# A change to a kernel

A Trainium2 kernel in raw Bass. Each change is traced through the code before it is run; then its result is given, and at the end why.

## The inputs

The reference program's inputs, by name, type and shape:

~~~text
L0_attn_x: float32 [4, 1024, 128]
L0_attn_c_attn_w: float32 [384, 128]
L0_attn_c_attn_b: float32 [384]
L0_attn_q2l_w: float32 [32, 8]
L0_attn_q2l_b: float32 [32]
L0_attn_kv2l_w: float32 [32, 8]
L0_attn_kv2l_b: float32 [32]
L0_attn_l2o_w: float32 [8, 32]
L0_attn_l2o_b: float32 [8]
L0_attn_wqk_w: float32 [32, 32]
L0_attn_wqk_b: float32 [32]
L0_attn_cproj_w: float32 [128, 128]
L0_attn_cproj_b: float32 [128]
L0_ffn_router_w: float32 [8, 128]
L0_ffn_w1: float32 [8, 128, 256]
L0_ffn_w2: float32 [8, 256, 128]
L0_c: float32 [4, 128]
L0_wmod: float32 [128, 768]
L1_attn_norm_w: float32 [128]
L1_attn_W1: float32 [128, 128]
L1_attn_W2: float32 [128, 128]
L1_attn_Wlast: float32 [128, 128]
L1_attn_conv_w: float32 [128, 3]
L1_attn_conv_b: float32 [128]
L1_attn_A: float32 [64]
L1_attn_Bw: float32 [64, 128]
L1_attn_Bb: float32 [64]
L1_attn_Cw: float32 [128, 64]
L1_attn_Cb: float32 [128]
L1_attn_Dw: float32 [128, 128]
L1_attn_Db: float32 [128]
L1_attn_dw: float32 [64, 128]
L1_attn_db: float32 [64]
L1_ffn_gate_weight: float32 [8, 128]
L1_ffn_W1: float32 [8, 128, 512]
L1_ffn_b1: float32 [8, 512]
L1_ffn_W2: float32 [8, 512, 128]
L1_ffn_b2: float32 [8, 128]
L1_ffn_Ws1: float32 [128, 512]
L1_ffn_bs1: float32 [512]
L1_ffn_Ws2: float32 [512, 128]
L1_ffn_bs2: float32 [128]
L1_c: float32 [4, 128]
L1_wmod: float32 [128, 768]
L2_attn_W_qkv: float32 [128, 3072]
L2_attn_W_out: float32 [1024, 128]
L2_ffn_W_fc: float32 [512, 128]
L2_ffn_W_proj: float32 [128, 512]
L2_c: float32 [4, 128]
L2_wmod: float32 [128, 768]
L3_attn_Wq: float32 [1024, 128]
L3_attn_Wk: float32 [256, 128]
L3_attn_Wv: float32 [256, 128]
L3_attn_Wo: float32 [128, 1024]
L3_ffn_weight: float32 [128, 128]
L3_ffn_aux_weight1: float32 [128, 128]
L3_ffn_aux_weight2: float32 [128, 128]
L3_ffn_bias: float32 [128]
L3_c: float32 [4, 128]
L3_wmod: float32 [128, 768]
~~~

## The kernel

This version passes the check below. Parts that the changes do not touch are left out, as marked.

~~~python
from contextlib import ExitStack
import numpy as np
import concourse.bass as bass
from concourse import mybir
F32, BF16, I32, U32, F32R = (mybir.dt.float32, mybir.dt.bfloat16, mybir.dt.int32, mybir.dt.uint32,
                             mybir.dt.float32r)
ALU, ACT, AX = mybir.AluOpType, mybir.ActivationFunctionType, mybir.AxisListType.X
ds = bass.ds
P = 128
B, T, C = 4, 1024, 128
NT = T // P
NTILES = B * NT
CHUNK = 512
NCH = T // CHUNK
LAYERS = 4
DEBUG = False
# ... lines 17 to 24 left out
class Ctx(dict):
    def __getattr__(self, name):
        return self[name]
def open_sb(nc, ctx, t, **shapes):
    for name, (shape, dt) in shapes.items():
        t[name] = ctx.enter_context(nc.sbuf_tensor(name, shape, dt))
def open_sems(nc, ctx, t, prefix, names):
    for n in names.split():
        t[n] = ctx.enter_context(nc.semaphore(prefix + n))
        t.finished.append(t[n])
# ... lines 35 to 38 left out
def await_loads(eng, t, names):
    for sem, count in {str(t.loads[n][0]): t.loads[n] for n in names.split()}.values():
        eng.wait_ge(sem, count)
APART = {}
def wait_apart(eng, sem, value):
# ... lines 44 to 55 stand in the diff
    ln_vector_scale(nc, dve, t, b)
def ln_vector_stats(nc, t, b):
    for j in range(NT):
        nc.vector.bn_stats(t.ln_st[:, j, :], t.x[:, ds(b * NT + j, 1), :]).then_inc(t.ln_stats, 1)
def ln_vector_aggregate(nc, dve, t, b):
    wait_apart(dve, t.ln_stats, b * NT + NT)
    for j in range(NT):
        nc.vector.bn_aggr(t.ln_mv[:, j, :], t.ln_st[:, j, :]).then_inc(t.ln_aggr, 1)
def ln_vector_scale(nc, dve, t, b):
    dve.wait_ge(t.ln_rstd, b + 1)
    for j in range(NT):
        nc.vector.tensor_scalar(t.xn[:, j, :], t.x[:, ds(b * NT + j, 1), :], t.ln_mv[:, j, 0:1],
                                t.ln_rs[:, j:j + 1], ALU.subtract, ALU.mult).then_inc(t.ln_xn, 1)
def ln_pool_rstd(nc, pool, t, b):
    wait_apart(pool, t.ln_aggr, b * NT + NT)
    nc.gpsimd.tensor_scalar(t.ln_ve[:, :], t.ln_mv[:, :, 1], LN_EPS, None, ALU.add).then_inc(t.ln_eps, 1)
    pool.wait_ge(t.ln_eps, b + 1)
    nc.gpsimd.tensor_tensor(t.ln_rs[:, :], t.ln_ve[:, :], t.minus_half[:, 0:NT], ALU.pow).then_inc(t.ln_rstd, 1)
# ... lines 74 to 77 left out
        mm = nc.tensor.transpose(t.ps_t[j // 4][:, (j % 4) * P:(j % 4 + 1) * P], t.xn[:, j, :], t.ident[:, :])
# ... lines 79 to 86 left out
def setup(nc, t, dram, weights):
    with ExitStack() as ctx:
        open_sb(nc, ctx, t, cT=([P, LAYERS * B], F32), sil=([P, LAYERS * B], F32),
                wmod=([P, LAYERS, 6 * C], F32), sil_rep=([P, LAYERS * B, P], F32),
                g_sign=([P, 2 * C], F32), g_abs=([P, 2 * C], F32))
        open_sems(nc, ctx, t, "setup_", "c_loaded wmod_loaded sil_done rep_done const_done id_zero id_done "
                  "mod_ps rows_ps mod_done sign_done abs_done rows_done")
        with nc.Block() as block:
            @block.sync
            def _(sp):
                sp.dma_start(t.cT[:, :], dram["cT"]).then_inc(t.c_loaded, 16)
                sp.dma_start(t.wmod[:, :, :], dram["wmod"].rearrange("l p n -> p l n")).then_inc(t.wmod_loaded, 16)
                sp.dma_start(t.x[:, :, :], dram["x"].rearrange("(n p) c -> p n c", p=P)).then_inc(t.x_loaded, 16)
                for name, dst, src in weights:
                    sp.dma_start(dst, src).then_inc(t.loads[name][0], 16)
                if DEBUG:
                    await_loads(sp, t, " ".join(name for name, _, _ in weights))
                    sp.wait_ge(t.x_loaded, 16)
# ... lines 105 to 116 left out
            def _(act):
                act.wait_ge(t.c_loaded, 16)
                nc.scalar.activation(t.sil[:, :], t.cT[:, :], ACT.Silu).then_inc(t.sil_done, 1)
# ... lines 120 to 140 left out
            def _(dve):
# ... lines 142 to 151 left out
                for n in range(LAYERS * B):
# ... lines 153 to 167 left out
                    dve.wait_ge(t.abs_done, n + 1)
# ... lines 169 to 175 stand in the diff
    UNITS_OF = [[unit for unit in UNIT_AT if n % shared == 0 or unit[0] == "q"] for n in range(B * groups)]
# ... lines 177 to 180 left out
    SLOTS = 4
# ... lines 182 to 187 left out
    NTC = len(turns)
# ... lines 189 to 195 stand in the diff
            "sc" + tag: ([P, SLOTS, H, T], F32), "pT" + tag: ([P, 2, NT * H, 2 * P], F32),
            "oT" + tag: ([P, groups * T], F32), "mask" + tag: ([P, CHUNK], F32),
            "low" + tag: ([P, SLOTS * H], F32), "low0" + tag: ([P, SLOTS * H], F32),
            "rsum" + tag: ([P, SLOTS * H], F32), "rinv" + tag: ([P, SLOTS * H], F32),
# ... lines 200 to 206 stand in the diff
        TURNED, VALUES, MISC = t.ps_t, t.ps_o[0], t.ps_o[1]
# ... lines 208 to 230 left out
        with nc.Block() as block:
            @block.sync
            def _(sp):
                sp.sem_inc(t.unit_done, 1)
# ... lines 235 to 240 stand in the diff
                pool.wait_ge(t.mask_zero, 1)
# ... lines 242 to 249 stand in the diff
                    n, kind, c = u
# ... lines 251 to 358 left out
            def _(dve):
# ... lines 360 to 399 left out
                def residual(b, i):
# ... lines 401 to 406 left out
                    dve.wait_ge(t.x_done, b * NT + (i + 1))
                def start():
                    dve.sem_inc(t.ev_done, EV0)
# ... lines 410 to 416 stand in the diff
                        unit(u, ps)
                    dve.wait_ge(t.mask_here, 1)
# ... lines 419 to 421 left out
                def group(n, g, side, first, last, next_b):
                    more = not last or next_b is not None
                    for s in range(NT):
# ... lines 425 to 438 left out
                        if next_b is not None and not last:
                            if s == 1:
                                ln_vector_stats(nc, t, next_b)
                            elif s == 2:
# ... lines 443 to 448 stand in the diff
                    take_output(n, groups - 1, PAIRS - 1)
# ... lines 450 to 505 left out
def compose_latent(nc, t):
    H = 4
    with ExitStack() as ctx:
        open_sb(nc, ctx, t, rep=([P, H + 1, P], F32))
        open_sems(nc, ctx, t, "lat_", "products_done rep_done bias_done rot_done sums_done const_ready")
        with nc.Block() as block:
# ... lines 512 to 541 left out
            def _(pe):
# ... lines 543 to 555 left out
                pe.wait_ge(t.loads["w_out0"][0], 1)
                nc.tensor.matmul(t.ps_o[1][:, 0:8], t.rot[:, :], t.lat_b[:, 0:8], start=True, stop=True)
                nc.tensor.matmul(t.ps_t[1][:, 0:C], t.rep[:, H, :], t.cprojT[:, :], start=True, stop=False)
# ... lines 559 to 565 stand in the diff
    UNITS_AT = {s: (2 * s - 4, 2 * s - 3) for s in range(2, NT)}
# ... lines 567 to 577 left out
    def split(s):
        tr = turns_of[s]
        cut = (len(tr) + 1) // 2
        return tr[:cut], UNITS_AT.get(s, ())[0:1], tr[cut:], UNITS_AT.get(s, ())[1:2]
    ring = []
    for s in range(NT):
        early, u0, late, u1 = split(s)
        ring += [("turn", c) for c in early] + [("unit", u) for u in u0] + [("turn", c) for c in late] + [("unit", u) for u in u1]
# ... lines 586 to 602 stand in the diff
        RING, VALUES = (t.ps_t[0], t.ps_t[1], t.ps_o[1]), t.ps_o[0]
# ... lines 604 to 636 left out
        with nc.Block() as block:
# ... lines 638 to 763 left out
            def _(dve):
# ... lines 765 to 800 left out
                def norm_ahead(b, c):
                    dve.wait_ge(t.ln_tr, b * NCH + (c + 1))
                    nc.vector.tensor_scalar(t.hT[:, c * CHUNK:(c + 1) * CHUNK], VALUES[:, :],
                                            t.modT[:, ds(b + CA * B, 1)], t.modT[:, ds(b + SA * B, 1)], ALU.mult, ALU.add)\
# ... lines 805 to 818 stand in the diff
                    dve.sem_inc(t.ev_done, EV0)
                    dve.sem_inc(t.pv_done, PV0)
                    dve.sem_inc(t.oR_done, OR0)
# ... lines 822 to 830 left out
                def group(n, g, side, first, last, next_b):
                    more = not last or next_b is not None
                    for s in range(NT):
# ... lines 834 to 851 left out
                        if next_b is not None and not last:
                            if s == 1:
                                ln_vector_stats(nc, t, next_b)
                            elif s == 2:
# ... lines 856 to 861 stand in the diff
# ... lines 862 to 923 left out
            def _(pool):
# ... lines 925 to 947 left out
                def group(n, g, side, first, last, next_b):
                    more = not last or next_b is not None
                    for s in range(NT):
# ... lines 951 to 954 left out
                        for u in UNITS_AT.get(s, ()) if more else ():
# ... lines 956 to 961 stand in the diff
def experts_tensor(nc, pe, t, b, w1, w2, hT, nf, units, extra=None, between=None, follows=False):
# ... lines 963 to 990 left out
def experts_scalar(nc, act, t, b, nf, units, func, bias, between=None, follows=False):
# ... lines 992 to 1001 left out
def experts_vector(nc, dve, t, b, units, weight, layer, ne, between=None):
# ... lines 1003 to 1024 left out
def ffn_residual(nc, dve, t, b, c, layer):
    k = b * NCH + (c + 1)
    nc.vector.tensor_tensor(t.acc[:, :, :], t.acc[:, :, :],
                            t.gate_rows[:, ds(b + layer * B, 1), C:2 * C].to_broadcast([P, 4, C]), ALU.mult)\
        .then_inc(t.gated_done, 1)
    dve.wait_ge(t.gated_done, k)
# ... lines 1031 to 1056 stand in the diff
                    pe.wait_ge(t.hT_ready, b * NCH + NCH)
# ... lines 1058 to 1061 left out
                def between(b):
                    def at(u):
                        if u == 4:
                            pe.wait_ge(t.lg_done, b)
                            ln_tensor_transpose(nc, pe, t, b)
                        elif u == 7:
                            route(b)
                    return at
# ... lines 1070 to 1078 left out
            def _(dve):
                def modulate(b):
                    ln_vector_modulate(nc, dve, t, b, 0, CB, SB,
                                       [t.f0_hT[:, b % 2, c * CHUNK:(c + 1) * CHUNK] for c in range(NCH)])
# ... lines 1083 to 1120 left out
                def between(b):
                    def at(u):
# ... lines 1123 to 1135 stand in the diff
                    act.wait_ge(t.step, b * STEP + 1)
                    nc.scalar.activation(t.eg[:, :], t.gap[:, :], ACT.Exp).then_inc(t.exp_done, 1)
                def between(b):
                    def at(u):
                        if u == 11:
                            gap_weight(b)
                    return at
                gap_weight(0)
                for b in range(B):
                    experts_scalar(nc, act, t, b, NF, units, ACT.Gelu, lambda e, f: 0.0,
# ... lines 1146 to 1157 stand in the diff
                s_w1=([P, 3, C], F32), s_w2=([P, C], F32), s_wl=([P, B, C], F32), s_negA=([P, 4], F32),
# ... lines 1159 to 1164 left out
        S, OO, TT = t.ps_s, t.ps_oo, t.ps_tt
        def half(a):
            return slice(a * H, (a + 1) * H)
        with nc.Block() as block:
            @block.scalar
            def _(act):
# ... lines 1171 to 1184 left out
                def normalise(b):
                    act.wait_ge(t.rr_done, b + 1)
                    if b:
# ... lines 1188 to 1194 stand in the diff
                        act.wait_ge(t.tr_done, 2 * b + c + 1)
# ... lines 1196 to 1251 left out
            def _(pool):
                await_loads(pool, t, "WlT")
                def deviation(b):
                    j = slice(b * NT, (b + 1) * NT)
                    pool.wait_ge(t.ln_aggr, (b + 1) * NT)
                    nc.gpsimd.tensor_scalar(t.s_ve[:, j], t.s_mv[:, j, 1], LN_EPS, None, ALU.add).then_inc(t.ln_eps, 1)
                    pool.wait_ge(t.ln_eps, b + 1)
                    nc.gpsimd.tensor_tensor(t.s_rs[:, j], t.s_ve[:, j], t.minus_half[:, 0:NT], ALU.pow).then_inc(t.ln_rstd, 1)
# ... lines 1260 to 1265 left out
                def modulate(b):
                    h = t.s_h[:, b * NT:(b + 1) * NT, :]
                    pool.wait_ge(t.ln_scaled, (b + 1) * NT)
                    nc.gpsimd.tensor_tensor(h, h, t.ca_rows[:, b:b + 1, :].to_broadcast([P, NT, C]), ALU.mult)\
                        .then_inc(t.scaled_p, 1)
                    pool.wait_ge(t.scaled_p, b - 1)
                    nc.gpsimd.tensor_tensor(h, h, t.sa_rows[:, b:b + 1, :].to_broadcast([P, NT, C]), ALU.add)\
                        .then_inc(t.h_p, 1)
                def carry(b):
# ... lines 1275 to 1277 left out
                    nc.gpsimd.tensor_tensor(h, h, t.gate_rows[:, b + B:b + B + 1, 0:C].to_broadcast([P, NT, C]), ALU.mult)\
# ... lines 1279 to 1285 stand in the diff
                root(0)
# ... lines 1287 to 1293 left out
                carry(1)
# ... lines 1295 to 1300 stand in the diff
                def columns(c):
                    return slice(c * CHUNK, (c + 1) * CHUNK)
                def turn(b):
                    if b == 2:
                        pe.wait_ge(t.bev_done, 1)
                    for j in range(NT):
                        if j % 4 == 0:
# ... lines 1308 to 1314 stand in the diff
                    if b:
# ... lines 1316 to 1389 left out
            def _(dve):
                await_loads(dve, t, "conv_rows norm_w Avec Cb Db W1T W2T")
                def statistics(b):
                    for r in range(b * NT, (b + 1) * NT):
                        nc.vector.bn_stats(t.s_st[:, r, :], t.x[:, r, :]).then_inc(t.ln_stats, 1)
                    dve.wait_ge(t.ln_stats, (b + 1) * NT)
                    for r in range(b * NT, (b + 1) * NT):
                        nc.vector.bn_aggr(t.s_mv[:, r, :], t.s_st[:, r, :]).then_inc(t.ln_aggr, 1)
                def scale(b):
                    dve.wait_ge(t.ln_rstd, b + 1)
                    for j in range(NT):
                        r = b * NT + j
                        nc.vector.tensor_scalar(t.s_h[:, r, :], t.x[:, r, :], t.s_mv[:, r, 0:1], t.s_rs[:, r:r + 1],
# ... lines 1403 to 1410 stand in the diff
                def negative_abs(p):
# ... lines 1412 to 1446 left out
                def residual(p):
                    for a in range(2):
                        b = 2 * p + a
                        x = t.x[:, b * NT:(b + 1) * NT, :]
                        dve.wait_ge(t.last_done, b + 1)
# ... lines 1452 to 1463 stand in the diff
                nc.vector.tensor_scalar(t.s_w2[:, :], t.W2T[:, :], t.norm_w[:, 0:1], None, ALU.mult).then_inc(t.w_done, 1)
                nc.vector.memset(t.s_xnT[:, :, 0:2], 0.0).then_inc(t.const_done, 1)
# ... lines 1466 to 1483 left out
                negative_abs(1)
# ... lines 1485 to 1494 stand in the diff
    NC = B * NCH
# ... lines 1496 to 1498 left out
    PIECES = 2 * NC * NF
# ... lines 1500 to 1505 stand in the diff
                cnt=([P, 2], F32), flag=([P, E8 * NTILES], F32), rank=([P, E8 * NTILES], F32),
# ... lines 1507 to 1511 left out
        with nc.Block("experts") as block:
# ... lines 1513 to 1626 left out
            def _(dve):
# ... lines 1628 to 1632 left out
                def modulate(b):
                    ln_vector_modulate(nc, dve, t, b, 1, CB, SB, [t.g_hT[:, b * T + c * CHUNK:b * T + (c + 1) * CHUNK]
                                                                  for c in range(NCH)])
                def scores(b):
# ... lines 1637 to 1643 stand in the diff
                        ln_vector_aggregate(nc, dve, t, b + 1)
# ... lines 1645 to 1715 left out
                for u, (c, e) in enumerate(units):
# ... lines 1717 to 1719 left out
                    for j in range(4):
                        k = 4 * c + j
                        if e > 1:
                            dve.wait_ge(t.acc_done, (u - 1) * 4 + (j + 1))
                        nc.vector.scalar_tensor_tensor(out=t.acc[:, j, :], in0=t.ps_y[u % 2][:, j * C:(j + 1) * C],
                                                       scalar=t.gate[:, k, e:e + 1], in1=t.acc[:, j, :],
# ... lines 1726 to 1731 stand in the diff
            def _(act):
# ... lines 1733 to 1750 left out
                experts_scalar(nc, act, t, 0, NF, units, ACT.Gelu_apprx_tanh,
# ... lines 1752 to 1770 stand in the diff
            @block.tensor
            def _(pe):
# ... lines 1773 to 1790 left out
                for b in range(B):
# ... lines 1792 to 1796 left out
                    for c in range(NCH):
# ... lines 1798 to 1803 stand in the diff
                    ln_scalar_modulate(nc, act, t, b, 2, CB, SB, [t.f2_hT[:, b % 2, c * CHUNK:(c + 1) * CHUNK] for c in range(NCH)])
# ... lines 1805 to 1812 stand in the diff
                            act.wait_ge(t.x_done, (b - 2) * NCH + (c + 1))
# ... lines 1814 to 1817 left out
            def _(dve):
# ... lines 1819 to 1840 left out
                def gate(b, c):
                    dve.wait_ge(t.fires, b * NCH * FIRES + (SEQ_STEPS - 1) * NCH + c + 1)
                    n = b + 2 * B
                    nc.vector.scalar_tensor_tensor(out=t.f2_s[:, c, :, :], in0=t.f2_s[:, c, :, :], scalar=1.0 / SEQ_STEPS,
                                                   in1=t.gate_rows[:, n:n + 1, C:2 * C].to_broadcast([P, 4, C]),
                                                   op0=ALU.mult, op1=ALU.mult).then_inc(t.gated_done, 1)
                def add(b, c):
# ... lines 1848 to 1860 stand in the diff
# ... lines 1861 to 1866 left out
# ... lines 1867 to 1887 stand in the diff
            def _(sp):
                for b in range(B):
                    sp.wait_ge(t.x_done, b * NCH + NCH)
                    sp.dma_start(out.rearrange("(b n p) c -> p b n c", p=P, n=NT)[:, ds(b, 1), :, :],
                                 t.x[:, ds(b * NT, NT), :].unsqueeze(1)).then_inc(t.stored, 16)
                sp.wait_ge(t.stored, 16 * B)
# ... lines 1894 to 1931 left out
            def _(dve):
# ... lines 1933 to 1938 left out
                def gate(b, c):
                    dve.wait_ge(t.tanh_done, b * NCH + (c + 1))
                    n = b + 3 * B
                    nc.vector.tensor_tensor(t.f3_o[:, c, :, :], t.f3_o[:, c, :, :],
                                            t.gate_rows[:, n:n + 1, C:2 * C].to_broadcast([P, 4, C]), ALU.mult).then_inc(t.gated_done, 1)
                def add(b, c):
# ... lines 1945 to 1951 stand in the diff
# ... lines 1952 to 1956 left out
                    for step in (gate, add):
                        for c in range(NCH):
# ... lines 1959 to 1965 stand in the diff
    ("gwT", [P, EXPERTS]), ("b1_cols", [P, 9 * 4]), ("b2_rows", [9, C]),
]
LATENT = [
    ("wqk_bd", [P, P]), ("wqk_b", [P, 1]), ("cos", [P, T]), ("sin", [P, T]),
]
FACTORS = [
# ... lines 1972 to 1975 left out
EXPERTS1 = [
    ("f1_w1", [P, 9, 512]), ("f1_w2", [P, 9, 4, C]),
    ("W1T", [P, C]), ("W2T", [P, C]), ("WlT", [P, C]), ("BwT", [P, 64]), ("CwT", [P, C]), ("DwT", [P, C]),
    ("dwT", [P, 64]), ("conv_rows", [P, 3 * C]), ("conv_b", [P, 1]), ("norm_w", [P, 1]), ("Avec", [P, 1]), ("Bb", [P, 1]),
    ("Cb", [P, 1]), ("Db", [P, 1]), ("db", [P, 1]),
]
# ... lines 1982 to 1986 left out
def open_weights(nc, ctx, t, dram, label, group):
    loads = []
    landed = ctx.enter_context(nc.semaphore(label + "_loaded"))
    t.finished.append(landed)
    for name, shape in group:
        open_sb(nc, ctx, t, **{name: (shape, F32)})
        t.loads[name] = (landed, 16 * len(group))
        dst = t[name]
        src = dram[name]
        if name in ROW_VECTORS:
# ... lines 1997 to 2023 stand in the diff
            loads += open_weights(nc, early, t, dram, "experts0", EXPERTS0)
            with ExitStack() as latent:
# ... lines 2026 to 2030 left out
                with ExitStack() as composing:
                    loads = open_weights(nc, composing, t, dram, "factors", FACTORS) + loads
# ... lines 2033 to 2063 stand in the diff
                def _(sp):
                    await_loads(sp, t, " ".join(name for name, _, _ in loads))
                    sp.dma_start(out.rearrange("(n p) c -> p n c", p=P), t.x[:, :, :]).then_inc(t.x_out, 16)
                    sp.wait_ge(t.x_out, 16)
# ... lines 2068 to 2138 left out
    dram = {k: nc.dram_tensor("in_" + k, list(v.shape), F32, kind="ExternalInput").ap() for k, v in arrays.items()}
# ... lines 2140 to 2149 left out
~~~

## The check

Each version is built for the chip and then run in the instruction-level simulator with its race detector on. The run must end, and the outputs must be finite and agree with the reference within bounds. A version can fail by a data race, a semaphore race, a deadlock, NaN or inf, wrong values, a read of memory that it has not written, or a refusal by the build. The simulator fills memory that was never written with NaN and refuses most reads of bytes that still belong to an earlier tile.

## Change 1, to the kernel above

~~~diff
--- before.py
+++ after.py
@@ -44,12 +44,19 @@
     eng.wait_ge(sem, value)
     eng.sem_inc(APART["sem"], 1)
 LN_SEMS = "ln_stats ln_aggr ln_eps ln_rstd ln_xn ln_tr hT_ready"
-def open_ln(nc, ctx, t, tag):
-    open_sb(nc, ctx, t, **{
-        "ln_st" + tag: ([P, NT, 6], F32), "ln_mv" + tag: ([P, NT, 2], F32), "ln_ve" + tag: ([P, NT], F32),
-        "ln_rs" + tag: ([P, NT], F32), "xn" + tag: ([P, NT, C], F32)})
-    for n in ("ln_st", "ln_mv", "ln_ve", "ln_rs", "xn"):
-        t[n] = t[n + tag]
+LN_TILES = "ln_st ln_mv ln_ve ln_rs xn"
+def open_norm(nc, ctx, t, prefix):
+    ahead = Ctx({n: t[n] for n in ("x", "minus_half", "finished") + tuple(LN_TILES.split())})
+    open_sems(nc, ctx, ahead, prefix, LN_SEMS)
+    return ahead
+def used_up(t, loads, stages, norm):
+    needed = [t.loads[n][0] for n in loads.split()] + [norm[s][n] for s in stages.split() for n in LN_SEMS.split()] + [t.x_out]
+    used = [sem for sem in t.finished if all(sem is not other for other in needed)]
+    t.finished[:] = needed
+    return used
+def adopt_norm(t, norm):
+    for n in LN_SEMS.split():
+        t[n] = norm[n]
 def ln_vector_normalise(nc, dve, t, b):
     ln_vector_stats(nc, t, b)
     ln_vector_aggregate(nc, dve, t, b)
@@ -169,7 +176,7 @@
                     nc.vector.scalar_tensor_tensor(out=t.gate_rows[:, n, :], in0=t.g_abs[:, :], scalar=0.25,
                                                    in1=t.g_sign[:, :], op0=ALU.max, op1=ALU.mult)\
                         .then_inc(t.rows_done, 1)
-def paired_attention(nc, t, layer, groups, w_dram, shared):
+def paired_attention(nc, t, layer, groups, w_dram, shared, norm, ahead, loads):
     H, D = 2, 64
     PAIRS = NT // 2
     UNIT_AT = {("k", 0): 2, ("q", 0): 3, ("v", 0): 4, ("k", 1): 5, ("q", 1): 6, ("v", 1): 7}
@@ -189,7 +196,7 @@
     def at(n, i):
         return (n, i) if i < NT else (n + 1, i - NT)
     with ExitStack() as ctx:
-        open_ln(nc, ctx, t, tag)
+        adopt_norm(t, norm)
         open_sb(nc, ctx, t, **{
             "hT" + tag: ([P, T], F32), "wbuf" + tag: ([P, 3 * C], F32),
             "qT" + tag: ([P, 2, T], F32), "kT" + tag: ([P, 2, T], F32), "vv" + tag: ([P, 2, NT, C], F32),
@@ -200,7 +207,7 @@
             "att_out" + tag: ([P, C], F32), "table_in" + tag: ([P, 1], F32)})
         for n in "hT wbuf qT kT vv sc pT oT mask low low0 rsum rinv att_out table_in".split():
             t[n] = t[n + tag]
-        open_sems(nc, ctx, t, f"att{layer}_", LN_SEMS + " w_here unit_done kq_read v_read table_here mask_zero mask_here "
+        open_sems(nc, ctx, t, f"att{layer}_", "w_here unit_done kq_read v_read table_here mask_zero mask_here "
                   "qk_done ev_done exp_done tr_done copied pv_done rinv_done norm_done o_done "
                   "out_done scaled_done x_done")
         SCORES = [[t.ps_s[slot][:, h * CHUNK:(h + 1) * CHUNK] for h in range(H)] for slot in range(2)]
@@ -235,6 +242,9 @@
                 for n in range(B * groups):
                     sp.wait_ge(t.unit_done, (MADE[last_unit(n - 1)] if n else 0) + 1)
                     sp.dma_start(t.wbuf[:, :], w_dram[n % groups, :, :]).then_inc(t.w_here, 16)
+                    if n == 0:
+                        for name, dst, src in loads:
+                            sp.dma_start(dst, src).then_inc(t.loads[name][0], 16)
             @block.gpsimd
             def _(pool):
                 nc.gpsimd.memset(t.mask[:, :], 0.0).then_inc(t.mask_zero, 1)
@@ -242,8 +252,9 @@
                 nc.gpsimd.affine_select(out=t.mask[:, CHUNK - P:CHUNK], in_=t.mask[:, CHUNK - P:CHUNK],
                                         compare_op=ALU.is_ge, fill=MASKED, base=0, pattern=[[-1, P]],
                                         channel_multiplier=1).then_inc(t.mask_here, 1)
-                with pool.Fori(0, B) as b:
+                for b in range(1, B):
                     ln_pool_rstd(nc, pool, t, b)
+                ln_pool_rstd(nc, pool, ahead, 0)
             @block.tensor
             def _(pe):
                 def unit(u, ps):
@@ -410,7 +421,6 @@
                     dve.sem_inc(t.o_done, O0)
                     dve.sem_inc(t.pv_done, PV0)
                     dve.sem_inc(t.scaled_done, SC0)
-                    ln_vector_normalise(nc, dve, t, 0)
                     ln_vector_modulate(nc, dve, t, 0, layer, CA, SA,
                                        [t.hT[:, c * CHUNK:(c + 1) * CHUNK] for c in range(NCH)])
                     for u, ps in first_units():
@@ -443,6 +453,13 @@
                                 ln_vector_aggregate(nc, dve, t, next_b)
                             elif s == 4:
                                 ln_vector_scale(nc, dve, t, next_b)
+                        elif n == B * groups - 2:
+                            if s == 1:
+                                ln_vector_stats(nc, ahead, 0)
+                            elif s == 2:
+                                ln_vector_aggregate(nc, dve, ahead, 0)
+                            elif s == 4:
+                                ln_vector_scale(nc, dve, ahead, 0)
                 def finish(b, next_b):
                     n = b * groups + (groups - 1)
                     take_output(n, groups - 1, PAIRS - 2)
@@ -559,7 +576,7 @@
                 for g in range(H):
                     mm = nc.tensor.matmul(t.ps_t[1][:, 0:C], t.rep[:, g, :], t.w_out[0][:, g, :], start=False, stop=(g == H - 1))
                 mm.then_inc(t.sums_done, 1)
-def latent_attention(nc, t):
+def latent_attention(nc, t, norm, ahead):
     H, D, G = 4, LATENT_DIM, 4
     UNITS = [(kind, c) for c in range(NCH) for kind in ("q", "rq", "k", "rk", "w", "v")]
     NU = len(UNITS)
@@ -586,17 +603,17 @@
     place = {entry: k for k, entry in enumerate(ring)}
     assert len(ring) % 3 == 0
     with ExitStack() as ctx:
-        open_ln(nc, ctx, t, tag)
+        adopt_norm(t, norm)
         open_sb(nc, ctx, t, **{
             "hT" + tag: ([P, T], F32), "qT" + tag: ([P, 2, T], F32), "kT" + tag: ([P, 2, T], F32),
             "vv" + tag: ([P, 2, NT, C], F32), "sc" + tag: ([P, H, ROOM * P], F32), "pT" + tag: ([P, NT * H, P], F32),
             "oT" + tag: ([P, G * T], F32), "mask" + tag: ([P, CHUNK], F32), "rope" + tag: ([P, 4, CHUNK], F32),
             "low" + tag: ([P, 4 * H], F32), "low0" + tag: ([P, 4 * H], F32),
-            "rsum" + tag: ([P, 4 * H], F32), "rinv" + tag: ([P, 2 * H], F32), "oR" + tag: ([P, 2, 2 * P], F32),
+            "rsum" + tag: ([P, 4 * H], F32), "rinv" + tag: ([P, 2 * H], F32), "oR" + tag: ([P, 2, 2 * P], F32), "att_out" + tag: ([P, C], F32),
             "table_in" + tag: ([P, 1], F32)})
-        for n in "hT qT kT vv sc pT oT mask rope low low0 rsum rinv oR table_in".split():
+        for n in "hT qT kT vv sc pT oT mask rope low low0 rsum rinv oR att_out table_in".split():
             t[n] = t[n + tag]
-        open_sems(nc, ctx, t, "att0_", LN_SEMS + " unit_done rope_read side_read rope_q rope_k table_here mask_zero mask_here "
+        open_sems(nc, ctx, t, "att0_", "unit_done rope_read side_read rope_q rope_k table_here mask_zero mask_here "
                   "qk_done ev_done exp_done tr_done copied pv_done rinv_done spread_done oR_done o_done "
                   "out_done biased_done scaled_done x_done")
         SCORES = [t.ps_s[h // 2][:, (h % 2) * CHUNK:(h % 2 + 1) * CHUNK] for h in range(H)]
@@ -805,14 +822,14 @@
                         .then_inc(t.hT_ready, 1)
                 def residual(b, i):
                     dve.wait_ge(t.out_done, b * NT + (i + 1))
-                    nc.vector.tensor_tensor(t.xn[:, 0, :], t.ps_o[i % 2][:, 0:C], t.out_b_rows[:, :], ALU.add)\
+                    nc.vector.tensor_tensor(t.att_out[:, :], t.ps_o[i % 2][:, 0:C], t.out_b_rows[:, :], ALU.add)\
                         .then_inc(t.biased_done, 1)
                     dve.wait_ge(t.biased_done, b * NT + (i + 1))
-                    nc.vector.tensor_tensor(t.xn[:, 0, :], t.xn[:, 0, :], t.gate_rows[:, ds(b, 1), 0:C], ALU.mult)\
+                    nc.vector.tensor_tensor(t.att_out[:, :], t.att_out[:, :], t.gate_rows[:, ds(b, 1), 0:C], ALU.mult)\
                         .then_inc(t.scaled_done, 1)
                     dve.wait_ge(t.scaled_done, b * NT + (i + 1 + SC0))
                     nc.vector.tensor_tensor(t.x[:, ds(b * NT + i, 1), :], t.x[:, ds(b * NT + i, 1), :],
-                                            t.xn[:, 0, :].unsqueeze(1), ALU.add).then_inc(t.x_done, 1)
+                                            t.att_out[:, :].unsqueeze(1), ALU.add).then_inc(t.x_done, 1)
                     dve.wait_ge(t.x_done, b * NT + (i + 1))
                 def start():
                     dve.wait_ge(t.x_loaded, 16)
@@ -856,6 +873,13 @@
                                 ln_vector_aggregate(nc, dve, t, next_b)
                             elif s == 4:
                                 ln_vector_scale(nc, dve, t, next_b)
+                        elif n == B * G - 2:
+                            if s == 1:
+                                ln_vector_stats(nc, ahead, 0)
+                            elif s == 2:
+                                ln_vector_aggregate(nc, dve, ahead, 0)
+                            elif s == 4:
+                                ln_vector_scale(nc, dve, ahead, 0)
                 def finish(b, next_b):
                     n = b * G + (G - 1)
                     row_scale(n, NT - 1)
@@ -956,6 +980,8 @@
                             unit(n + 1, u, 1 - side)
                         if next_b is not None and not last and s == 2:
                             ln_pool_rstd(nc, pool, t, next_b)
+                        elif n == B * G - 2 and s == 2:
+                            ln_pool_rstd(nc, pool, ahead, 0)
                 def finish(b, next_b):
                     normalise(b * G + (G - 1), G - 1, NT - 1)
                 over_batches(start, group, finish, pool)
@@ -1031,26 +1057,30 @@
     xs = t.x[:, ds(b * NT + 4 * c, 4), :]
     nc.vector.tensor_tensor(xs, xs, t.acc[:, :, :], ALU.add).then_inc(t.x_done, 1)
     dve.wait_ge(t.x_done, k)
-FFN_SEMS = LN_SEMS + " h_done act_done y_done acc_done gated_done x_done"
+FFN_SEMS = "h_done act_done y_done acc_done gated_done x_done"
 def open_ffn(nc, ctx, t, layer, nf):
     tag = f"_F{layer}"
-    open_ln(nc, ctx, t, tag)
     open_sb(nc, ctx, t, **{"hid" + tag: ([P, 2, nf, CHUNK], F32), "acc" + tag: ([P, 4, C], F32)})
     t["hid"], t["acc"] = t["hid" + tag], t["acc" + tag]
     t["ps_h"] = [t.ps_s[i // 2][:, (i % 2) * CHUNK:(i % 2 + 1) * CHUNK] for i in range(4)]
     t["ps_y"] = t.ps_o
-def moe_top2(nc, t):
+def moe_top2(nc, t, norm, ahead, loads, used):
     F, NF = 256, 2
     units = [(c, e) for c in range(NCH) for e in range(EXPERTS)]
     E8 = EXPERTS
     STEP = 8
     with ExitStack() as ctx:
         open_ffn(nc, ctx, t, 0, NF)
+        adopt_norm(t, norm)
         open_sb(nc, ctx, t, f0_hT=([P, 2, T], F32), lg=([P, NT, E8], F32), top=([P, NT, E8], F32),
                 topi=([P, NT, E8], U32), topf=([P, NT, 2], F32), gap=([P, NT], F32), eg=([P, NT], F32),
                 den=([P, NT], F32), pw=([P, NT, 2], F32), hot=([P, 2, NT, E8], F32), gw=([P, 2, NT, E8], F32))
         open_sems(nc, ctx, t, "moe0_", FFN_SEMS + " lg_ps lg_done top_done idx_done step exp_done gw_done")
         with nc.Block() as block:
+            @block.sync
+            def _(sp):
+                for name, dst, src in loads:
+                    sp.dma_start(dst, src).then_inc(t.loads[name][0], 16)
             @block.tensor
             def _(pe):
                 def route(b):
@@ -1123,13 +1153,21 @@
                         if u in pieces:
                             pieces[u](b)
                     return at
+                def scan_norm(u):
+                    if u == 0:
+                        ln_vector_stats(nc, ahead, 0)
+                    elif u == 1:
+                        ln_vector_aggregate(nc, dve, ahead, 0)
+                    elif u == 3:
+                        ln_vector_scale(nc, dve, ahead, 0)
                 await_loads(dve, t, "iota8")
                 for u in sorted(pieces):
-                    pieces[u](0)
+                    if u >= 5:
+                        pieces[u](0)
                 for b in range(B):
                     dve.wait_ge(t.step, b * STEP + STEP)
                     experts_vector(nc, dve, t, b, units, lambda b, c, j, e: t.gw[:, b % 2, 4 * c + j, e:e + 1], 0, E8,
-                                   between=between(b + 1) if b + 1 < B else None)
+                                   between=between(b + 1) if b + 1 < B else scan_norm)
             @block.scalar
             def _(act):
                 def gap_weight(b):
@@ -1146,12 +1184,15 @@
                                    between=between(b + 1) if b + 1 < B else None, follows=b > 0)
             @block.gpsimd
             def _(pool):
-                for b in range(B):
+                for b in range(1, B):
                     ln_pool_rstd(nc, pool, t, b)
-def gated_scan(nc, t):
+                for sem in used:
+                    pool.sem_clear(sem)
+                ln_pool_rstd(nc, pool, ahead, 0)
+def gated_scan(nc, t, norm, ahead):
     H, PAIRS = 64, B // 2
     with ExitStack() as ctx:
-        open_sb(nc, ctx, t, s_h=([P, B * NT, C], F32), s_xn=([P, NT, C], F32), s_xnT=([P, 2, 2 + T], F32),
+        open_sb(nc, ctx, t, s_h=([P, B * NT, C], F32), s_xnT=([P, 2, 2 + T], F32),
                 s_xc=([P, B, T], F32), s_sz=([P, B, T], F32), s_v=([P, PAIRS, T], F32), s_a=([P, PAIRS, T], F32),
                 s_dl=([P, PAIRS, T], F32), s_bv=([P, PAIRS, T], F32), s_cum=([P, PAIRS, 1 + T], F32),
                 s_ones=([P, T], F32), s_ms=([P, B * NT], F32), s_me=([P, B * NT], F32), s_rr=([P, B * NT], F32),
@@ -1188,7 +1229,7 @@
                         act.wait_ge(t.tr_done, 2 * b)
                     for j in range(NT):
                         r = b * NT + j
-                        nc.scalar.activation(t.s_xn[:, j, :], t.s_h[:, r, :], ACT.Copy, scale=t.s_rr[:, r:r + 1])\
+                        nc.scalar.activation(t.xn[:, j, :], t.s_h[:, r, :], ACT.Copy, scale=t.s_rr[:, r:r + 1])\
                             .then_inc(t.sxn_done, 1)
                 def take_turned(b):
                     for c in range(NCH):
@@ -1279,7 +1320,8 @@
                         .then_inc(t.tmp_done, 1)
                     pool.wait_ge(t.tmp_done, b + 1)
                     nc.gpsimd.tensor_tensor(x, x, h, ALU.add).then_inc(t.res_done, 1)
-                deviation(0)
+                pool.sem_inc(t.ln_eps, 1)
+                pool.sem_inc(t.ln_rstd, 1)
                 deviation(1)
                 for b in range(B):
                     nc.gpsimd.tensor_tensor(t.s_wl[:, b, :], t.WlT[:, :], t.gate_rows[:, b + B, 0:C], ALU.mult).then_inc(t.wl_done, 1)
@@ -1295,6 +1337,7 @@
                 root(3)
                 carry(2)
                 carry(3)
+                ln_pool_rstd(nc, pool, ahead, 0)
             @block.tensor
             def _(pe):
                 await_loads(pe, t, "BwT CwT DwT dwT")
@@ -1308,7 +1351,7 @@
                             pe.wait_ge(t.sxn_done, b * NT + j + 4)
                             if b:
                                 pe.wait_ge(t.tev_done, 2 * (b - 1) + j // 4 + 1)
-                        mm = nc.tensor.transpose(t.ps_t[j // 4][:, (j % 4) * P:(j % 4 + 1) * P], t.s_xn[:, j, :], t.ident[:, :])
+                        mm = nc.tensor.transpose(t.ps_t[j // 4][:, (j % 4) * P:(j % 4 + 1) * P], t.xn[:, j, :], t.ident[:, :])
                         if j % 4 == 3:
                             mm.then_inc(t.tr_done, 1)
                 def convolve(b):
@@ -1403,8 +1446,9 @@
                                                 ALU.subtract, ALU.mult).then_inc(t.ln_scaled, 1)
                 def modulate(b):
                     h = t.s_h[:, b * NT:(b + 1) * NT, :]
-                    dve.wait_ge(t.ln_scaled, (b + 1) * NT)
-                    nc.vector.tensor_tensor(h, h, t.ca_rows[:, b:b + 1, :].to_broadcast([P, NT, C]), ALU.mult)\
+                    if b:
+                        dve.wait_ge(t.ln_scaled, (b + 1) * NT)
+                    nc.vector.tensor_tensor(h, h if b else t.xn[:, :, :], t.ca_rows[:, b:b + 1, :].to_broadcast([P, NT, C]), ALU.mult)\
                         .then_inc(t.scaled_v, 1)
                     dve.wait_ge(t.scaled_v, b + 1)
                     nc.vector.tensor_tensor(h, h, t.sa_rows[:, b:b + 1, :].to_broadcast([P, NT, C]), ALU.add).then_inc(t.h_v, 1)
@@ -1452,12 +1496,14 @@
                         dve.wait_ge(t.res_done, b + 1)
                         nc.vector.tensor_tensor(x, (OO, TT)[a][:, :].rearrange("p (j c) -> p j c", c=C), x, ALU.add)\
                             .then_inc(t.x_done, 1)
-                statistics(0)
+                dve.sem_inc(t.ln_stats, NT)
+                dve.sem_inc(t.ln_aggr, NT)
+                dve.sem_inc(t.ln_scaled, NT)
+                dve.wait_ge(norm.ln_xn, NT)
+                modulate(0)
                 nc.vector.scalar_tensor_tensor(out=t.s_negA[:, 0:1], in0=t.Avec[:, :], scalar=-1.0, in1=t.Avec[:, :],
                                                op0=ALU.mult, op1=ALU.min).then_inc(t.a0, 1)
                 statistics(1)
-                scale(0)
-                modulate(0)
                 nc.vector.scalar_tensor_tensor(out=t.s_w1[:, :, :], in0=t.W1T[:, :].unsqueeze(1).to_broadcast([P, 3, C]),
                                                scalar=t.norm_w[:, 0:1], in1=t.conv_rows[:, :].rearrange("p (k c) -> p k c", c=C),
                                                op0=ALU.mult, op1=ALU.mult).then_inc(t.w_done, 1)
@@ -1485,10 +1531,14 @@
                 gated(0)
                 decay(1)
                 residual(0)
+                ln_vector_stats(nc, ahead, 0)
+                ln_vector_aggregate(nc, dve, ahead, 0)
                 state(1)
+                dve.wait_ge(t.tr_done, 2 * B)
+                ln_vector_scale(nc, dve, ahead, 0)
                 gated(1)
                 residual(1)
-def moe_global(nc, t):
+def moe_global(nc, t, norm, ahead, used):
     F, NF = 512, 4
     NE = EXPERTS + 1
     E8 = EXPERTS
@@ -1500,6 +1550,7 @@
     NORM_PIECES, SOFTMAX_PIECES, TAIL_PIECES = 19, 5, 6
     with ExitStack() as ctx:
         open_ffn(nc, ctx, t, 1, NF)
+        adopt_norm(t, norm)
         open_sb(nc, ctx, t, g_hT=([P, B * T], F32), sc=([P, NTILES, E8], F32), sc_mx=([P, NTILES], F32),
                 sc_sum=([P, NTILES], F32), sc_e=([P, E8, NTILES], F32), gate=([P, NTILES, NE], F32),
                 gateT=([NE, B * T], F32), thr=([P, 1], I32), cand=([P, 1], I32), inc=([P, 1], I32),
@@ -1637,7 +1688,6 @@
                     dve.wait_ge(t.lg_ps, b + 1)
                     nc.vector.tensor_copy(t.sc[:, b * NT:(b + 1) * NT, :],
                                           LOGITS[:, 0:NT * E8].rearrange("p (j e) -> p j e", e=E8)).then_inc(t.lg_done, 1)
-                ln_vector_normalise(nc, dve, t, 0)
                 for b in range(B):
                     if b + 1 < B:
                         ln_vector_stats(nc, t, b + 1)
@@ -1726,6 +1776,12 @@
                                                        op0=ALU.mult, op1=ALU.add).then_inc(t.acc_done, 1)
                     if e == E8 - 1 and c + 1 < NC:
                         keep_turned(c + 1)
+                    if c == NC - 1 and e == 2:
+                        ln_vector_stats(nc, ahead, 0)
+                    elif c == NC - 1 and e == 3:
+                        ln_vector_aggregate(nc, dve, ahead, 0)
+                    elif c == NC - 1 and e == 5:
+                        ln_vector_scale(nc, dve, ahead, 0)
                     if e == E8:
                         residual(c)
             @block.scalar
@@ -1752,19 +1808,23 @@
                                lambda e, f: t.b1_cols[:, e * NF + f:e * NF + f + 1])
             @block.gpsimd
             def _(pool):
-                for b in range(B):
+                for b in range(1, B):
                     ln_pool_rstd(nc, pool, t, b)
+                for sem in used:
+                    pool.sem_clear(sem)
+                ln_pool_rstd(nc, pool, ahead, 0)
 def ln_scalar_modulate(nc, act, t, b, layer, scale, shift, hT):
     for c in range(NCH):
         act.wait_ge(t.ln_tr, b * NCH + (c + 1))
         nc.scalar.activation(hT[c], t.ps_t[c][:, :], ACT.Identity, bias=t.modT[:, b + (layer * 6 + shift) * B:b + (layer * 6 + shift) * B + 1],
                              scale=t.modT[:, b + (layer * 6 + scale) * B:b + (layer * 6 + scale) * B + 1]).then_inc(t.hT_ready, 1)
-def spiking_mlp(nc, t):
+def spiking_mlp(nc, t, norm, ahead):
     NF = 4
     U = NCH * NF
     with ExitStack() as ctx:
         open_ffn(nc, ctx, t, 2, NF)
-        open_sb(nc, ctx, t, f2_hT=([P, 2, T], F32), f2_r=([P, NCH, NF, CHUNK], F32), f2_y=([P, 2, NCH, 4, C], F32),
+        adopt_norm(t, norm)
+        open_sb(nc, ctx, t, f2_hT=([P, 2, T], F32), f2_y=([P, 2, NCH, 4, C], F32),
                 f2_n=([P, 2, NCH, 4, C], F32), f2_t=([P, NCH, 4, C], F32), f2_s=([P, NCH, 4, C], F32))
         open_sems(nc, ctx, t, "mlp2_", FFN_SEMS + " sq_done taken drift fires")
         with nc.Block() as block:
@@ -1798,6 +1858,10 @@
                         project(b, c)
             @block.scalar
             def _(act):
+                def square(b, i):
+                    act.wait_ge(t.act_done, b * U + i + 1)
+                    r = t.hid[:, i // NF, i % NF, :]
+                    nc.scalar.activation(r, r, ACT.Square).then_inc(t.sq_done, 1)
                 for b in range(B):
                     if b >= 2:
                         act.wait_ge(t.h_done, (b - 1) * U)
@@ -1805,8 +1869,11 @@
                     for i in range(U):
                         act.wait_ge(t.h_done, b * U + i + 1)
                         if b:
-                            act.wait_ge(t.sq_done, (b - 1) * U + i + 1)
-                        nc.scalar.activation(t.f2_r[:, i // NF, i % NF, :], t.ps_h[i % 4], ACT.Relu).then_inc(t.act_done, 1)
+                            act.wait_ge(t.y_done, (b - 1) * NCH + i // NF + 1)
+                        nc.scalar.activation(t.hid[:, i // NF, i % NF, :], t.ps_h[i % 4], ACT.Relu).then_inc(t.act_done, 1)
+                        if i:
+                            square(b, i - 1)
+                    square(b, U - 1)
                     for c in range(NCH):
                         act.wait_ge(t.y_done, b * NCH + (c + 1))
                         if b >= 2:
@@ -1848,13 +1915,12 @@
                     dve.wait_ge(t.gated_done, b * NCH + (c + 1))
                     xs = t.x[:, b * NT + 4 * c:b * NT + 4 * c + 4, :]
                     nc.vector.tensor_tensor(xs, xs, t.f2_s[:, c, :, :], ALU.add).then_inc(t.x_done, 1)
-                ln_vector_normalise(nc, dve, t, 0)
                 for b in range(B):
-                    if b + 1 < B:
-                        ln_vector_stats(nc, t, b + 1)
-                        ln_vector_aggregate(nc, dve, t, b + 1)
-                        dve.wait_ge(t.ln_tr, b * NCH + NCH)
-                        ln_vector_scale(nc, dve, t, b + 1)
+                    coming, k = (t, b + 1) if b + 1 < B else (ahead, 0)
+                    ln_vector_stats(nc, coming, k)
+                    ln_vector_aggregate(nc, dve, coming, k)
+                    dve.wait_ge(t.ln_tr, b * NCH + NCH)
+                    ln_vector_scale(nc, dve, coming, k)
                     for c in range(NCH):
                         first(b, c)
                     for s in range(1, SEQ_STEPS):
@@ -1867,21 +1933,14 @@
                 dve.wait_ge(t.x_done, B * NCH)
             @block.gpsimd
             def _(pool):
-                ln_pool_rstd(nc, pool, t, 0)
-                for b in range(B):
-                    if b + 1 < B:
-                        ln_pool_rstd(nc, pool, t, b + 1)
-                    for i in range(U):
-                        pool.wait_ge(t.act_done, b * U + i + 1)
-                        if b:
-                            pool.wait_ge(t.y_done, (b - 1) * NCH + i // NF + 1)
-                        r = t.f2_r[:, i // NF, i % NF, :]
-                        nc.gpsimd.tensor_tensor(t.hid[:, i // NF, i % NF, :], r, r, ALU.mult).then_inc(t.sq_done, 1)
-def linear_chain(nc, t, out):
+                for b in range(1, B):
+                    ln_pool_rstd(nc, pool, t, b)
+                ln_pool_rstd(nc, pool, ahead, 0)
+def linear_chain(nc, t, out, norm):
     with ExitStack() as ctx:
-        open_ln(nc, ctx, t, "_F3")
+        adopt_norm(t, norm)
         open_sb(nc, ctx, t, f3_hT=([P, 2, T], F32), f3_o=([P, NCH, 4, C], F32), f3_m=([P, 4, C], F32))
-        open_sems(nc, ctx, t, "chain3_", LN_SEMS + " weight_ps weight_sb y_done biased tanh_done gated_done x_done stored")
+        open_sems(nc, ctx, t, "chain3_", "weight_ps weight_sb y_done biased tanh_done gated_done x_done stored")
         t["ps_y"] = t.ps_o
         with nc.Block() as block:
             @block.sync
@@ -1945,7 +2004,6 @@
                     dve.wait_ge(t.gated_done, b * NCH + (c + 1))
                     xs = t.x[:, b * NT + 4 * c:b * NT + 4 * c + 4, :]
                     nc.vector.tensor_tensor(xs, xs, t.f3_o[:, c, :, :], ALU.add).then_inc(t.x_done, 1)
-                ln_vector_normalise(nc, dve, t, 0)
                 for b in range(B):
                     if b + 1 < B:
                         ln_vector_stats(nc, t, b + 1)
@@ -1959,7 +2017,7 @@
                             step(b, c)
             @block.gpsimd
             def _(pool):
-                for b in range(B):
+                for b in range(1, B):
                     ln_pool_rstd(nc, pool, t, b)
 ALWAYS = [
     ("router", [P, EXPERTS]), ("iota8", [P, EXPERTS]),
@@ -1997,27 +2055,23 @@
             src = src.to_broadcast([P, shape[1]])
         loads.append((name, dst[tuple(slice(None) for _ in shape)], src))
     return loads
-def load_weights(nc, t, label, loads):
-    with nc.Block(label + "_weights") as block:
-        @block.sync
-        def _(sp):
-            for name, dst, src in loads:
-                sp.dma_start(dst, src).then_inc(t.loads[name][0], 16)
-            if DEBUG:
-                await_loads(sp, t, loads[0][0])
 def build(nc, dram, out, last=99, first=0):
     t = Ctx()
     t["finished"] = []
     with ExitStack() as ctx:
         APART["sem"] = ctx.enter_context(nc.semaphore("waits_apart"))
         open_sb(nc, ctx, t, x=([P, NTILES, C], F32), ident=([P, P], F32),
-                tri=([P, P], F32), ones=([P, P], F32), minus_half=([P, NT], F32), modT=([P, LAYERS * 6 * B], F32),
+                tri=([P, P], F32), ones=([P, P], F32), minus_half=([P, NT], F32),
+                ln_st=([P, NT, 6], F32), ln_mv=([P, NT, 2], F32), ln_ve=([P, NT], F32), ln_rs=([P, NT], F32),
+                xn=([P, NT, C], F32), modT=([P, LAYERS * 6 * B], F32),
                 gate_rows=([P, LAYERS * B, 2 * C], F32), sa_rows=([P, B, C], F32), ca_rows=([P, B, C], F32))
         t["ps_s"] = [ctx.enter_context(nc.psum_tensor(f"ps_s{i}", [P, 2 * CHUNK], F32)) for i in range(2)]
         t["ps_tt"], t["ps_oo"] = (ctx.enter_context(nc.psum_tensor(n, [P, 2 * CHUNK], F32)) for n in ("ps_t", "ps_o"))
         t["ps_t"] = [t.ps_tt[:, i * CHUNK:(i + 1) * CHUNK] for i in range(2)]
         t["ps_o"] = [t.ps_oo[:, i * CHUNK:(i + 1) * CHUNK] for i in range(2)]
         open_sems(nc, ctx, t, "", "x_loaded x_out")
+        norm = {stage: open_norm(nc, ctx, t, stage + "_") for stage in
+                ("att0", "moe0", "scan0", "moe1", "att2")}
         t["w_out"], t["loads"] = {}, {}
         loads = open_weights(nc, ctx, t, dram, "always", ALWAYS)
         with ExitStack() as early:
@@ -2033,31 +2087,27 @@
                     setup(nc, t, dram, loads)
                     compose_latent(nc, t)
                 if first < 1 <= last:
-                    latent_attention(nc, t)
-            load_weights(nc, t, "experts1", open_weights(nc, early, t, dram, "experts1", EXPERTS1))
+                    latent_attention(nc, t, norm["att0"], norm["moe0"])
+            loads = open_weights(nc, early, t, dram, "experts1", EXPERTS1)
             if first < 2 <= last:
-                moe_top2(nc, t)
+                moe_top2(nc, t, norm["moe0"], norm["scan0"], loads,
+                         used_up(t, "gwT f1_w1 f0_w1", "moe0 scan0 moe1 att2", norm))
             if first < 3 <= last:
-                gated_scan(nc, t)
+                gated_scan(nc, t, norm["scan0"], norm["moe1"])
             if first < 4 <= last:
-                moe_global(nc, t)
-        with nc.Block("recycle") as block:
-            @block.gpsimd
-            def _(pool):
-                for sem in t.finished:
-                    pool.sem_clear(sem)
+                moe_global(nc, t, norm["moe1"], norm["att2"], used_up(t, "gwT f1_w1", "moe1 att2", norm))
+        norm.update({stage: open_norm(nc, ctx, t, stage + "_") for stage in ("mlp2", "att3", "chain3")})
         loads = open_weights(nc, ctx, t, dram, "late", LATE)
-        load_weights(nc, t, "late", loads)
         for layer in (2, 3):
             t.w_out[layer] = t[f"w_out{layer}"]
         if first < 5 <= last:
-            paired_attention(nc, t, 2, 8, dram["wqkv2"], 1)
+            paired_attention(nc, t, 2, 8, dram["wqkv2"], 1, norm["att2"], norm["mlp2"], loads)
         if first < 6 <= last:
-            spiking_mlp(nc, t)
+            spiking_mlp(nc, t, norm["mlp2"], norm["att3"])
         if first < 7 <= last:
-            paired_attention(nc, t, 3, 8, dram["wqkv3"], 2)
+            paired_attention(nc, t, 3, 8, dram["wqkv3"], 2, norm["att3"], norm["chain3"], [])
         if first < 8 <= last:
-            linear_chain(nc, t, out)
+            linear_chain(nc, t, out, norm["chain3"])
         else:
             with nc.Block() as block:
                 @block.sync
~~~

### Trace

1. The diff, in order.
- `open_ln` goes. `open_norm`, `used_up` and `adopt_norm` arrive: one semaphore set per stage, shared tiles ln_st, ln_mv, ln_ve, ln_rs, xn.
- `paired_attention`: batch 0 is normalised earlier, `ahead` runs at n == B*groups-2, and late loads move into its sync queue.
- `latent_attention`: `att_out` replaces `xn[:, 0, :]`; `ahead` on DVE and Pool.
- `moe_top2`: experts1 loads on SP, `scan_norm` at u = 0, 1, 3 of the last batch, clears of `used` on Pool.
- `gated_scan`: `s_xn` becomes `t.xn`, batch 0 counts come from `sem_inc`, `modulate(0)` reads xn, `ahead` runs after `residual(0)`.
- `moe_global`: `ahead` in chunk NC-1, clears of `used`.
- `spiking_mlp`: the square moves from Pool to ACT, in place in `hid`; `ahead` at b = 3.
- `linear_chain`: no normalisation of batch 0. `build`: global tiles, no recycle block.

2. Does `ahead` hold every name its helpers use? `open_norm` copies x, minus_half, finished and the five tiles, then opens LN_SEMS. `ln_pool_rstd` needs ln_aggr, ln_ve, ln_mv, ln_eps, minus_half, ln_rs and ln_rstd: all present.

3. Counts across a stage border. Latent increments moe0.ln_stats by 8, ln_aggr by 8, ln_eps by 1, ln_rstd by 1 and ln_xn by 8. In moe0, batch 1 waits for 16 on ln_stats and Pool's range(1, B) waits for 16 on ln_aggr, then ln_eps 2. Batch 3 reaches 32 and 4. Consistent.

4. The clears. `used_up` is evaluated before `moe_top2` opens its own semaphores, so those are not in the list. Kept are the semaphores of gwT, f1_w1 and f0_w1, four norm sets and x_out. The rest belong to setup, composing and latent blocks. The second call, at moe_global, lists f0_w1's semaphore, moe0's and scan's, while moe1 and att2 are kept. No printed wait of the clearing stage uses a listed semaphore. The allocator's reuse of numbers is not printed.

5. Latent's scratch. `att_out` is written by the biased add, waited through biased_done, scaled, waited through scaled_done, then added to x and waited through x_done. With xn free of that scratch, `ln_vector_scale(nc, dve, ahead, 0)` in group 14 meets only PE's transposes of batch 3, which `norm_ahead` awaited through ln_tr. `over_batches` is left out.

6. moe0's `scan_norm`. At b = 3 DVE first waits step >= 32, which follows the routing of batch 3, itself after its transposes. So xn may be overwritten at u = 3. x of batch 0 was closed by `ffn_residual`'s `dve.wait_ge(t.x_done, k)`. ln_rstd comes from Pool after range(1, B) and the clears, with no cycle.

7. Scan, batch 0. `dve.sem_inc(t.ln_stats, NT)` gives 8; `statistics(1)` adds 8 and waits 16. Pool's ln_eps is 1, `deviation(1)` waits 2. `modulate(0)` comes after `dve.wait_ge(norm.ln_xn, NT)`, reads xn and writes h; the next op waits scaled_v >= 1. ACT's `normalise(0)` overwrites xn only after rr_done >= 1, whose role is the root of statistics of h; those follow h. This closes.

8. Scan, xn at the end. PE increments tr_done twice per batch, 8 in all. DVE waits `t.tr_done, 2 * B` = 8 before `ln_vector_scale(nc, dve, ahead, 0)`. The wait stands in front of the write, so the transposes are done.

9. Scan, x in the same place. The queue is now `residual(0)`, `ln_vector_stats(nc, ahead, 0)`, `ln_vector_aggregate`, `state(1)`. What does residual(0) leave behind? For a = 0 it waits last_done >= 1 and res_done >= 1, then runs `nc.vector.tensor_tensor(x, (OO, TT)[a]..., x, ALU.add)` with `.then_inc(t.x_done, 1)`, writing x rows 0 to 7. For a = 1 it waits last_done >= 2 and res_done >= 2, and writes rows 8 to 15. The printed hunk then goes straight to the body, so the function ends without a wait on x_done. Next, `nc.vector.bn_stats(t.ln_st[:, j, :], t.x[:, ds(j, 1), :])` reads rows 0 to 7.

10. Does anything order that read after that write? Both are on VectorE, so they issue in order. The Trainium skill's Vector engine page says the drain does not make a same-engine read-after-write safe and that the compiler wants a semaphore for it; it also reports that one intervening op removed the stale read in its measurement. The a = 1 add intervenes, but that is timing, not a completion wait. The waits at a = 1 are on Pool's res_done 2 and on last_done 2, which concern batch 1's carry and its last matmul; neither printed increment follows DVE's x_done 1. The hidden part of `carry` is lines 1275 to 1277, between the h slice and the gate multiply.

11. How does the passing code treat such pairs? `ln_vector_aggregate` waits for all eight bn_stats even though the first is eight ops back. `ffn_residual` ends with a wait on x_done, and latent's `residual` too. In the earlier scan nothing on DVE read x of batch 0 after `residual(0)`, so that function needed no trailing wait; the new bn_stats gives it a reader. The wait on ahead.ln_stats comes after the read and concerns the aggregate only.

12. Spiking, the same question. At b = 3 `bn_stats` reads x of batch 0, added at b = 0. ACT at b = 2 waits x_done (b-2)*2 + c + 1 = 1, 2 before work that DVE's b = 2 steps consume (those lines are partly left out), so that pair has a chain. The square: ACT waits act_done for i, squares in place, and Relu at b waits y_done of the previous batch. Closed.

13. moe_global reads x of batch 0 in chunk 7, after its own `residual(c)` of the earlier chunks, whose body is left out. Space: the shared tiles take 4416 B per partition, mostly moved from the stages, and `f2_r` gives back 16 KiB.

14. Weighing: the strongest place is x rows 0 to 7 in the scan, where the new bn_stats follows a VectorE add with no wait on x_done between; it is present on every schedule. The other new accesses close. The forecast is a data race there, with some room for the clears or an unseen ordering.

Verdict before the run: it fails with a data race (chance of passing: 27 in 100).

### Result

The version failed with a data race.

~~~text
RaceCondition: Single-core race (core 0)
READ(x) without proper synchronization with prior op WRITE(x) which is DVE instruction #2606, but this READ is only synchronized with DVE instructions through #2603.
Prior Instruction I-17191 : DVE TensorTensor wait:S[scan_res_done]>=1 out=[dt.float32@x_set:[[4096, 128], [1, 1024]]] in=[dt.float32@ps_o_set:[[1024, 128], [1, 1024]], dt.float32@x_set:[[4096, 128], [1, 1024]]] op=AluOpType.add  update:S[scan_x_done]++1
Current Instruction I-17195 : DVE BNStats out=[dt.float32@ln_st_set:[[48, 128], [1, 6]]] in=[dt.float32@x_set:[[4096, 128], [1, 128]]]  update:S[moe1_ln_stats]++1
~~~

## Trying a fix

Steps 9 to 11 found this fault: the prior write, DVE #2606 waiting `scan_res_done` >= 1, is the a = 0 add of `residual(0)`; the read counted on `moe1_ln_stats` is `ln_vector_stats(nc, ahead, 0)`, synchronized only through #2603. A wait on `x_done` must stand between them.

~~~diff
--- before.py
+++ after.py
@@ -1532,4 +1532,5 @@
                 decay(1)
                 residual(0)
+                dve.wait_ge(t.x_done, 2)
                 ln_vector_stats(nc, ahead, 0)
                 ln_vector_aggregate(nc, dve, ahead, 0)
~~~

`residual(0)` increments `x_done` once for each a, so the count 2 covers both adds, rows 0 to 7 included, and the increments of `residual(1)` come after the wait on the same engine. No space is added. The remaining risk is a fault hidden behind this one: Pool's `carry(3)`, whose waits are partly left out, must finish before `ln_vector_scale(nc, dve, ahead, 0)`, and the semaphore clears have not yet been reached in `moe_global`. The patch itself looks exact. Chance of passing: 77 in 100.

The patched version passed the check.

The pass confirms that the unwaited `x_done` was the fault, and that neither `carry(3)` nor the clears hid a second one in the simulator; the patched version was not run on a chip. The wait cures the race but adds more order than needed: "The patch itself looks exact" is false, since count 2 also awaits the batch 1 add on rows 8 to 15, unread here. It takes back no part of the change.

## Why change 1 failed

The message shows that queue order on VectorE does not order a read after a write; the patched version's pass shows that a wait on the writer's semaphore does. In the passing kernel the rows were read by `ln_vector_normalise(nc, dve, t, 0)` in the next stage's own block. For a chip it stays unclear whether the read would be stale, with the batch 1 add in between.

The trace in hindsight. Steps 9 and 10 decided it, and step 11 gave the missing wait. Step 10 has two slips that do not touch the verdict. The lines left out of `carry`, 1275 to 1277, come directly after `def carry(b):`, so they do not follow a printed h slice. The increment of `last_done` is not printed either, so only that of `res_done` could be checked there. The patched version's pass settles in the simulator the doubts left open in steps 4, 5, 12 and 13: the clears, the shared `xn`, the spiking stage's read of x, and the read of x in chunk 7 of `moe_global`. Step 13 leaned on `residual(c)` of `moe_global`, whose body is left out; step 5 on `over_batches`, and step 12 on partly hidden lines. Step 10 kept the chip's timing apart from the checker's rule, as it should.

To carry over. When a later stage's read is moved up into an earlier stage, check that the read comes after a wait, direct or through a chain of waits, or an explicit drain, for the completion of the last write of those rows. The block boundary that stood between them is gone, and sharing one VectorE queue does not replace it.
